# A change to a kernel

A Trainium2 kernel in raw Bass. Each change is traced through the code before it is run; then its result is given, and at the end why.

## The inputs

The reference program's inputs, by name, type and shape:

~~~text
x: float32 [2, 512, 512]
ctx_2048: float32 [2, 1024, 512]
mask_BxS2_bk0: bool [2, 1024]
mask_BxS2_ff1: float32 [2, 1024]
L0_attn_Wq: float32 [512, 512]
L0_attn_Wk: float32 [512, 512]
L0_attn_Wv: float32 [512, 512]
L0_attn_Wo: float32 [512, 512]
L0_ffn_gate_weight: float32 [16, 512]
L0_ffn_e_score_correction_bias: float32 [16]
L0_ffn_gate_proj: float32 [16, 352, 512]
L0_ffn_up_proj: float32 [16, 352, 512]
L0_ffn_down_proj: float32 [16, 512, 352]
L0_ffn_shared_gate_w: float32 [704, 512]
L0_ffn_shared_up_w: float32 [704, 512]
L0_ffn_shared_down_w: float32 [512, 704]
L1_attn_w_in: float32 [3072, 512]
L1_attn_w_out: float32 [512, 2048]
L1_attn_rms_w: float32 [512]
L1_xattn_Wq: float32 [512, 512]
L1_xattn_bq: float32 [512]
L1_xattn_Wk: float32 [512, 512]
L1_xattn_bk: float32 [512]
L1_xattn_Wv: float32 [512, 512]
L1_xattn_bv: float32 [512]
L1_xattn_Wqf: float32 [64, 32]
L1_xattn_Wkf: float32 [64, 32]
L1_xattn_Wo: float32 [512, 512]
L1_xattn_bo: float32 [512]
L1_ffn_w_shared1: float32 [512, 352]
L1_ffn_w_shared2: float32 [352, 512]
L1_ffn_w1: float32 [8, 512, 352]
L1_ffn_w2: float32 [8, 352, 512]
L1_ffn_w_router: float32 [512, 8]
~~~

## The kernel

This version passes the check below. Parts that the changes do not touch are left out, as marked.

~~~python
from contextlib import ExitStack
import concourse.bass as bass
from concourse import mybir
F32 = mybir.dt.float32
F32R = mybir.dt.float32r
BF16 = mybir.dt.bfloat16
I32 = mybir.dt.int32
U8 = mybir.dt.uint8
ALU = mybir.AluOpType
ACT = mybir.ActivationFunctionType
AX = mybir.AxisListType
P = 128
B, T, D = 2, 512, 512
NTOK = B * T
NT = NTOK // P
TT = T // P
KD = D // P
SC = 1024
CT = SC // P
INNER = 352
ITILES = [(0, 128), (128, 128), (256, 96)]
# ... lines 22 to 28 stand in the diff
    def plan(self, key, by=1):
        assert key not in self.value, key
        self.planned += by
        self.value[key], self.by[key] = self.planned, by
    def after(self, *key):
        return self.sem, self.value[key]
    def up(self, *key):
        step = 16 if self.by[key] >= 16 else 1
        self.raised[key] = self.raised.get(key, 0) + step
        assert self.raised[key] <= self.by[key], key
        return self.sem, step
# ... lines 40 to 42 left out
    def up(self):
        self.n += 1
        return self.sem, 1
    def now(self):
        return self.sem, self.n
class Kernel:
# ... lines 49 to 54 left out
        self.bank = [ctx.enter_context(nc.psum_tensor(f"bank{i}", [P, 512], F32)) for i in range(8)]
    def event(self, name, stage=""):
        name = name if name in SHARED or not stage else f"{stage}_{name}"
        if name not in self.signals:
            self.signals[name] = Signal(self.ctx.enter_context(self.nc.semaphore(name)))
        return self.signals[name]
# ... lines 61 to 102 left out
    def sb(self, name, shape, dt=F32, scope=None):
        return (scope or self.ctx).enter_context(self.nc.sbuf_tensor(name, [P] + list(shape), dt))
def product(pe, out, lhs, rhs, first=True, last=True, check=True):
    n = len(lhs)
    for i, ((lh, ll), (rh, rl)) in enumerate(zip(lhs, rhs)):
        for j, (a, b) in enumerate(((lh, rh), (lh, rl), (ll, rh))):
            m = pe.matmul(out, a, b, start=first and i == 0 and j == 0, stop=last and i == n - 1 and j == 2,
                          skip_group_check=not check)
    return m
def low_part(dve, lo, src, hi, scale=None, bias=None):
    hi = hi.bitcast(F32)
    if bias is not None:
        return dve.scalar_tensor_tensor(out=lo, in0=src, scalar=bias, in1=hi, op0=ALU.add, op1=ALU.subtract)
    if scale is not None:
        return dve.scalar_tensor_tensor(out=lo, in0=src, scalar=scale, in1=hi, op0=ALU.mult, op1=ALU.subtract)
    return dve.tensor_tensor(lo, src, hi, ALU.subtract)
class Norm:
    def __init__(self, k, name, sb, y=None, rms=None, banks=None):
# ... lines 121 to 161 left out
    def small(self, n, of=1):
        return self.k.bank[6][:, n * NT:(n + of) * NT]
    def dve_head(self):
        e, d = self.k.dve, self.k.d
        even, odd = self.stats[:, :, 1:3], self.stats[:, :, 4:6]
        half, sums, twice, var, dif, mean = (*(self.small(n) for n in (2, 3, 4, 5)), self.u[:, 0:NT], self.moments[:, :])
        e.wait_ge(*d.now())
        e.tensor_copy(half, even[:, :, 0]).then_inc(*d.up())
        e.tensor_copy(sums, even[:, :, 1]).then_inc(*d.up())
        e.wait_ge(*d.now())
        e.scalar_tensor_tensor(out=dif, in0=half, scalar=1.0, in1=odd[:, :, 0], op0=ALU.mult, op1=ALU.subtract).then_inc(
            *d.up())
        e.scalar_tensor_tensor(out=twice, in0=half, scalar=1.0, in1=odd[:, :, 0], op0=ALU.mult, op1=ALU.add).then_inc(*d.up())
        e.scalar_tensor_tensor(out=sums, in0=sums, scalar=1.0, in1=odd[:, :, 1], op0=ALU.mult, op1=ALU.add).then_inc(*d.up())
        e.scalar_tensor_tensor(out=half, in0=half, scalar=1.0, in1=odd[:, :, 0], op0=ALU.mult, op1=ALU.subtract).then_inc(
            *d.up())
        e.wait_ge(*d.now())
        e.scalar_tensor_tensor(out=dif, in0=half, scalar=D / 4.0, in1=dif, op0=ALU.mult, op1=ALU.mult).then_inc(*d.up())
# ... lines 180 to 196 left out
    def dve_low(self, i):
        e, ts, src = self.k.dve, slice(i * P, i * P + P), self._turned(i)
# ... lines 199 to 230 left out
    def act_tile(self, i):
        e, ts, src = self.k.act, slice(i * P, i * P + P), self._turned(i)
# ... lines 233 to 277 left out
    def pool_tile(self, i):
# ... lines 279 to 281 left out
        e.wait_ge(*self.s_y.after(self.name, i))
        m = e.tensor_scalar(X[:, i, :], X[:, i, :], self.ln[:, i:i + 1], self.shift[:, i:i + 1], ALU.mult, ALU.add)
        if i == NT - 1:
            m.then_inc(*self.s_x.up(self.name))
class Attention:
    SLOTS, SR, TR, OB = 3, 4, 3, 7
    E_AT = [0, 128, 384, 768]
    CHUNKS = [[(3, 0)], [(2, 0), (0, 384)], [(1, 0)]]
    P_AT = [0, 512, 1024, 896]
    TCHUNKS = [[(0, 0)], [(1, 0), (3, 384)], [(2, 0)]]
    P_CHUNK = [(0, 512), (512, 512), (1024, 256)]
    STEPS = 4
    def __init__(self, k, name, w_qkv, w_out, heads, qtiles, hd, rotary=None, rms=None):
        self.k, self.name, self.w_qkv, self.w_out = k, name, w_qkv, w_out
        self.heads, self.qtiles, self.hd, self.rotary = heads, qtiles, hd, rotary
        self.scale = float(hd) ** -0.5
        self.scope = s = ExitStack()
        sb = lambda nm, shape, dt=F32: k.sb(f"{name}_{nm}", shape, dt, s)
        self.kt, self.vt, self.wt = qtiles, qtiles + 1, qtiles + 2
        self.WH, self.WL = sb("WH", [2 * qtiles + 2, KD, P], F32R), sb("WL", [2 * qtiles + 2, KD, P], F32R)
        self.raw = sb("raw", [2, KD, P])
        self.QH, self.QL = sb("QH", [qtiles, NTOK], F32R), sb("QL", [qtiles, NTOK], F32R)
        if rotary is None:
            self.QS, self.KS = sb("QS", [heads, NTOK], F32R), sb("KS", [heads, NTOK], F32R)
# ... lines 306 to 312 stand in the diff
        self.top, self.total, self.inv = (sb(x, [self.SLOTS, 4]) for x in ("top", "total", "inv"))
# ... lines 314 to 316 left out
            self.zeros = sb("zeros", [D])
# ... lines 318 to 323 stand in the diff
        self.jobs = [(j,) + job for j in range(self.STEPS) for job in self.per_step]
        K, V = self.kt, self.vt
        if rotary is None:
            self.FIRST = [[("P", K, 0)], [("P", 0, 0)], [("P", V, 0)], [("T", 0)]]
            self.FILL = [[("P", K, 1), ("O", 2, -1), ("O", 3, -1)], [("P", 0, 1)], [("P", V, 1)],
# ... lines 329 to 333 left out
        else:
            self.FIRST = [[("P", K, 0)], [("P", 3, 0)], [("P", V, 0)], [("T", 0), ("P", 0, 0)]]
            self.FILL = [[("P", 1, 0)], [("P", 2, 0)], [("P", K, 1)], [("O", 4, -1), ("O", 5, -1)],
                         [("P", 3, 1)], [("O", 6, -1), ("O", 7, -1)], [("P", V, 1)], [("T", 1), ("P", 0, 1)],
                         [("P", 1, 1)], [("P", 2, 1)], [("P", K, 0, 1)], [("O", 0), ("O", 1)], [("P", 3, 0, 1)],
                         [("O", 2), ("O", 3)], [("P", V, 0, 1)], [("T", 0, 1), ("P", 0, 0, 1)]]
# ... lines 340 to 346 stand in the diff
    def fill(self, m):
        if m < 0:
            return [(x[0], 0) + x[1:] for x in self.FIRST[m - self.begin]] if m >= self.begin else []
        of, (j, n) = [], divmod(m, self.J)
# ... lines 351 to 364 left out
        (j, n), of = divmod(m, self.J), []
# ... lines 366 to 370 left out
    def plan(self):
        k, N = self.k, self.name
        sig = lambda x: k.event(x, "a")
# ... lines 374 to 376 left out
        self.s_stack = [[sig(f"stack{s}{part}") for part in range(2)] for s in range(2)]
        self.s_proj, self.s_vt, self.s_s, self.s_tp, self.s_av, self.s_out = map(sig, (
            "proj", "vt", "s", "tp", "av", "out"))
        self.s_whi, self.s_hi, self.s_vev, self.s_vhi, self.s_ex, self.s_phi, self.s_ohi, self.s_rhi = map(
            sig, ("whi", "hi", "vev", "vhi", "ex", "phi", "ohi", "rhi"))
# ... lines 382 to 387 stand in the diff
                self.loads.setdefault(m - (self.LEAD.get(x[1], 1) if m >= 0 else 1), []).append(x)
# ... lines 389 to 402 left out
        for m in self.loops:
# ... lines 404 to 441 left out
            if 0 <= m < self.M:
                j, b, r, h = self.jobs[m]
                for ci in range(3):
                    for s in (self.s_s, self.s_ex, self.s_tp, self.s_phi, self.s_plo):
                        s.plan((N, m, ci))
                    for i, _ in self.CHUNKS[ci]:
                        self.s_mx.plan((N, m, i))
                self.s_inv.plan((N, m))
# ... lines 450 to 458 stand in the diff
        if self.rotary is None:
            to, parts = (self.QS, (g, f, g)) if c < self.qtiles else (self.KS, (g, g, f))
            return [[(to[x * hd:(x + 1) * hd, h, a], part[ps, :]) for h, ps in heads for x, part in enumerate(parts)]
                    for heads in (self.head_rows[:2], self.head_rows[2:])]
        up, dn = slice(0, hd), slice(hd, P)
# ... lines 464 to 471 left out
        e, N = self.k.sp, self.name
# ... lines 473 to 499 left out
    def _move(self, e, x, half):
        event = self.s_stack[self.slot[x]][half]
        for to, of in self.moves(*x)[half]:
            e.dma_start(to.bitcast(F32), of.bitcast(F32)).then_inc(*event.up(self.name, *x))
    def _load(self, x):
# ... lines 505 to 507 left out
        src = (self.w_out[j, :, c - self.wt, :].rearrange("p (k n) -> p k n", k=KD) if c >= self.wt else
               self.w_qkv[j, :, c, :, :])
        e.dma_start(self.raw[:, r, :, :], src).then_inc(*self.s_w[r].up(self.name, j, c))
# ... lines 511 to 517 left out
    def pool(self, entry):
        e, N = self.k.pool, self.name
        if entry is not None:
            e.wait_ge(*entry)
        if self.rotary is None:
            e.memset(self.zeros[:, :], 0.0).then_inc(*self.k.s_zeros.up())
# ... lines 524 to 531 stand in the diff
                        channel_multiplier=1).then_inc(*self.s_zero.up(N))
        if self.rotary is not None:
            e.wait_ge(*self.norm.s_y.after(N, TT - 1))
        for x in self.split(self.begin - 1):
# ... lines 536 to 556 left out
    def _pool_weights(self, j, c):
        e, N = self.k.pool, self.name
        e.wait_ge(*self.s_whi.after(N, j, c))
        low_part(e, self.WL[:, c, :, :], self.raw[:, self.raw_slot[j, c], :, :], self.WH[:, c, :, :]).then_inc(
            *self.s_wlo.up(N, j, c))
    def act(self, entry):
# ... lines 563 to 568 stand in the diff
                self._act_weights(*x)
            if 2 <= m < self.M + 2:
                for ci, (at, size) in enumerate(self.P_CHUNK):
                    bank = self.k.bank[self.SR + (3 * (m - 2) + ci) % self.TR]
                    e.wait_ge(*self.s_tp.after(N, m - 2, ci))
                    e.activation(self.PH[m % 2][:, at:at + size], bank[:, 0:size], ACT.Copy).then_inc(
                        *self.s_phi.up(N, m - 2, ci))
            if 0 <= m < self.M:
                sl = m % self.SLOTS
                for ci, chunk in enumerate(self.CHUNKS):
                    e.wait_ge(*self.s_mx.after(N, m, chunk[-1][0]))
# ... lines 580 to 583 left out
                    x.then_inc(*self.s_ex.up(N, m, ci))
# ... lines 585 to 589 left out
            if m < 0:
                self.norm.act_tile(NT + m)
                for x in self.projected(m - 1):
                    if x in self.shared_moves:
                        e.wait_ge(*self.s_lo.after(N, *x))
# ... lines 595 to 605 stand in the diff
            s = self.slot[x]
            e.wait_ge(*self.s_p3.after(N, *x))
            e.activation(self.g[s], self.f[s].bitcast(F32), ACT.Copy,
                         scale=self.scale if x[1] < self.qtiles else 1.0).then_inc(*self.s_rhi.up(N, *x))
# ... lines 610 to 612 left out
    def _act_weights(self, j, c):
        e, N = self.k.act, self.name
# ... lines 615 to 618 left out
        e.activation(self.WH[:, c, :, :], self.raw[:, r, :, :], ACT.Copy).then_inc(*self.s_whi.up(N, j, c))
    def _act_fill(self, m):
        e, N = self.k.act, self.name
        for x in self.fill(m):
# ... lines 623 to 625 left out
            if x[0] == "T":
                _, j, b = x
                src = bank[:, :].rearrange("p (i c) -> p i c", i=TT)
                if j == 0 and b == 0:
# ... lines 630 to 636 stand in the diff
            e.wait_ge(*self.s_proj.after(N, j, c, b))
            for moved in self.free[x[1:]]:
                e.wait_ge(*moved)
            if c == self.vt:
                e.activation(self.staged[j, b], bank[:, :], ACT.Copy).then_inc(*self.s_vev.up(N, j, b))
                continue
            s = self.slot[x[1:]]
            if self.rotary is not None:
                e.activation(self.f[s].bitcast(F32), bank[:, :], ACT.Copy).then_inc(*self.s_hi.up(N, j, c, b))
            else:
                e.activation(self.g[s], bank[:, :], ACT.Copy, scale=self.scale if c < self.qtiles else 1.0).then_inc(
                    *self.s_hi.up(N, j, c, b))
    def dve(self, entry, loaded=None):
        e, N, X = self.k.dve, self.name, self.k.X
# ... lines 651 to 660 left out
        for m in self.loops:
            if m == self.M and self.rotary is None:
                e.wait_ge(*self.k.s_cleared.after())
            if 0 <= m < self.M:
                sl = m % self.SLOTS
                for ci, chunk in enumerate(self.CHUNKS):
                    bank = self.k.bank[self.score_bank[m, ci]]
                    e.wait_ge(*self.s_s.after(N, m, ci))
# ... lines 669 to 672 left out
                                               self.top[:, sl, i:i + 1]).then_inc(*self.s_mx.up(N, m, i))
            if 1 <= m <= self.M:
# ... lines 675 to 680 stand in the diff
                    e.wait_ge(*self.s_rhi.after(N, *x))
                    low_part(e, self.f[s], self.f[s].bitcast(F32), self.g[s],
                             scale=self.scale if x[1] < self.qtiles else None).then_inc(*self.s_lo.up(N, *x))
                for x in self.projected(m - 1):
                    self._dve_rotate(x)
            if 2 <= m < self.M + 2:
                for ci, (at, size) in enumerate(self.P_CHUNK):
                    bank = self.k.bank[self.SR + (3 * (m - 2) + ci) % self.TR]
                    e.wait_ge(*self.s_phi.after(N, m - 2, ci))
                    low_part(e, self.PL[m % 2][:, at:at + size], bank[:, 0:size],
                             self.PH[m % 2][:, at:at + size]).then_inc(*self.s_plo.up(N, m - 2, ci))
# ... lines 692 to 703 stand in the diff
        e.wait_ge(*self.s_turn[s].after(N, *x))
        e.tensor_tensor(f, f, self.cos_sin[:, 0, :], ALU.mult).then_inc(*self.s_p1.up(N, *x))
# ... lines 706 to 708 left out
    def _dve_fill(self, m):
        e, N, X = self.k.dve, self.name, self.k.X
        for x in self.fill(m):
            bank = self.k.bank[self.fill_bank[x]]
            if x[0] == "P":
# ... lines 714 to 718 left out
                low_part(e, self.f[s], bank[:, :], self.g[s], scale=self.scale if c < self.qtiles else None).then_inc(
                    *self.s_lo.up(N, j, c, b))
            elif x[0] == "T":
# ... lines 722 to 729 stand in the diff
                e.wait_ge(*self.s_out.after(N, j, g))
                if j:
# ... lines 732 to 738 left out
    def pe(self, entry):
        e, N = self.k.pe, self.name
        if entry is not None:
            e.wait_ge(*entry)
        emptied = {}
        self.norm.pe_half()
        for m in self.loops:
            if m == 0 and self.rotary is not None:
                self._pe_fill(m, emptied)
# ... lines 748 to 754 stand in the diff
                self.norm.pe_tile(NT + m)
                emptied[m % 4] = self.norm.s_lo.after(N, NT + m)
            if 3 <= m < self.M + 3:
                self._pe_values(m - 3, emptied)
    def _pe_fill(self, m, emptied):
        e, N, Q = self.k.pe, self.name, self.qtiles
        y = lambda kk, a: (self.k.YH[:, kk, a], self.k.YL[:, kk, a])
        for x in self.fill(m):
            bk = self.fill_bank[x]
            bank = self.k.bank[bk]
            if x[0] == "P":
# ... lines 766 to 771 left out
                product(e, bank[:, :], [(self.WH[:, c, kk, :], self.WL[:, c, kk, :]) for kk in range(KD)],
                        [y(kk, slice(b * T, b * T + T)) for kk in range(KD)]).then_inc(*self.s_proj.up(N, j, c, b))
# ... lines 774 to 785 left out
            else:
                _, j, g = x
                if bk in emptied:
                    e.wait_ge(*emptied[bk])
# ... lines 790 to 796 stand in the diff
                    *self.s_out.up(N, j, g))
                emptied[bk] = self.s_x.after(N, j, g)
    def _pe_scores(self, m, emptied):
        e, N = self.k.pe, self.name
        j, b, r, h = self.jobs[m]
        if h % (self.heads // 2) == 0:
            part = h // (self.heads // 2)
            e.wait_ge(*self.s_stack[self.slot[j, r, b]][part].after(N, j, r, b))
            if r == self.queries[0]:
                e.wait_ge(*self.s_stack[self.slot[j, self.kt, b]][part].after(N, j, self.kt, b))
        for ci, chunk in enumerate(self.CHUNKS):
# ... lines 808 to 811 left out
            for i, off in chunk:
# ... lines 813 to 816 left out
                else:
                    for x, keys in enumerate((self.KH, self.KL)):
                        t = e.matmul(bank[:, off:off + w], (self.QH, self.QL)[h][:, r, qs], keys[:, h, ks],
# ... lines 820 to 828 stand in the diff
            for sblk, off in chunk:
                for i in range(sblk, TT):
                    at = off + (i - sblk) * P
                    if ci == 0:
                        e.wait_ge(*self.s_nrm.after(N, m, i))
                    t = e.transpose(self.k.bank[bk][:, at:at + P],
                                    self.E[sl][:, self.E_AT[i] + sblk * P:self.E_AT[i] + (sblk + 1) * P],
                                    self.k.ident[:, :])
            t.then_inc(*self.s_tp.up(N, m, ci))
            emptied[bk] = self.s_plo.after(N, m, ci)
    def _pe_values(self, m, emptied):
        e, N = self.k.pe, self.name
# ... lines 841 to 859 stand in the diff
        self.scope.close()
        return self.s_x.after(self.name, self.STEPS - 1, NT - 1)
class Memory:
    HALF = CT // 2
    def __init__(self, k, ctxT, ctx_rows, mask):
        self.k, self.ctxT, self.rows, self.mask = k, ctxT, ctx_rows, mask
        self.scale = float(D) ** -0.5
        self.scope = s = ExitStack()
        sb = lambda nm, shape, dt=F32: k.sb(f"m_{nm}", shape, dt, s)
# ... lines 869 to 874 left out
        self.PH, self.PL = [sb(f"PH{i}", [SC], F32R) for i in range(2)], [sb(f"PL{i}", [SC], F32R) for i in range(2)]
# ... lines 876 to 878 left out
        sig = lambda x: k.event(x, "m")
# ... lines 880 to 910 left out
    def sp(self, entry):
# ... lines 912 to 916 left out
        for b in range(B):
# ... lines 918 to 924 left out
            e.dma_start(self.rraw[:, :, :], self.rows[b]).then_inc(*self.s_r.up(b))
# ... lines 926 to 947 left out
    def _context_low(self, e, b, which, event):
        for kk in which:
            e.wait_ge(*self.s_chi.after(b, kk))
            low_part(e, self.CL[:, kk, :], self.craw[:, kk, :], self.CH[:, kk, :]).then_inc(*event.up(b, kk))
    def _rows_low(self, e, b, which, event):
        for c in which:
            e.wait_ge(*self.s_rhi.after(b, c))
            low_part(e, self.RL[:, c, :], self.rraw[:, c, :], self.RH[:, c, :]).then_inc(*event.up(b, c))
    def act(self, entry):
# ... lines 957 to 964 left out
        for n in range(NT + 2):
            if n == TT:
                self._context_high(1)
            if 1 <= n <= NT:
                i = n - 1
                for h in range(2):
# ... lines 971 to 973 left out
                    e.activation(self.PH[i % 2][:, h * 512:h * 512 + 512], self.k.bank[4 + h][:, :], ACT.Copy).then_inc(
# ... lines 975 to 985 left out
    def _context_high(self, b):
# ... lines 987 to 989 left out
        for kk in range(KD):
# ... lines 991 to 994 left out
            e.activation(self.CH[:, kk, :], self.craw[:, kk, :], ACT.Copy).then_inc(*self.s_chi.up(b, kk))
    def _rows_high(self, b):
# ... lines 997 to 1000 left out
        for c in range(CT):
            e.activation(self.RH[:, c, :], self.rraw[:, c, :], ACT.Copy).then_inc(*self.s_rhi.up(b, c))
# ... lines 1003 to 1033 left out
    def _dve_top(self, n):
# ... lines 1035 to 1041 left out
        e.tensor_scalar(nb, nb, self.scale, None, ALU.mult).then_inc(*self.s_nb.up(n))
    def _dve_weights(self, i):
        e, d, inv = self.k.dve, self.k.d, self.inv[:, i:i + 1]
        for h in range(2):
            a = slice(h * 512, h * 512 + 512)
            e.wait_ge(*self.s_phi.after(i, h))
            low_part(e, self.PL[i % 2][:, a], self.k.bank[4 + h][:, :], self.PH[i % 2][:, a]).then_inc(*self.s_plo.up(i, h))
# ... lines 1049 to 1073 left out
        emptied = {}
# ... lines 1075 to 1089 left out
        e, b, bk = self.k.pe, i // TT, 6 + i % 2
# ... lines 1091 to 1093 left out
        if bk in emptied:
# ... lines 1095 to 1099 left out
        emptied[bk] = self.s_x.after(i)
    def _pe_transposes(self, i, emptied):
        e = self.k.pe
        e.wait_ge(*self.s_ex.after(i, 1))
        for h in range(2):
            if 4 + h in emptied:
                e.wait_ge(*emptied[4 + h])
            for c in range(self.HALF):
                at = (h * self.HALF + c) * P
                m = e.transpose(self.k.bank[4 + h][:, c * P:(c + 1) * P], self.E[i % 2][:, at:at + P], self.k.ident[:, :])
            m.then_inc(*self.s_tp.up(i, h))
            emptied[4 + h] = self.s_plo.after(i, h)
# ... lines 1112 to 1128 left out
    def freed(self):
        raw = [self.s_clo_pool.after(B - 1, KD - 1), self.s_clo_dve.after(B - 1, KD - 2)]
        rows = [self.s_rlo_pool.after(B - 1, CT - 2), self.s_rlo_dve.after(B - 1, CT - 1)]
# ... lines 1132 to 1135 left out
class Mixture:
    XB, OB, UB, DB = 3, 2, 3, 3
# ... lines 1138 to 1142 left out
        sb = lambda nm, shape, dt=F32: k.sb(f"{name}_{nm}", shape, dt, s)
        self.sb = sb
# ... lines 1145 to 1152 left out
        self.rows = [sb(f"row{i}", [D])[:, :] for i in range(NT)]
# ... lines 1154 to 1163 left out
        self.bs, self.sc, self.den = sb("bs", [R]), sb("sc", [NT, R]), sb("den", [NT])
# ... lines 1165 to 1171 left out
        self.first, self.last = NT, NT + self.NR - 1
# ... lines 1173 to 1180 left out
        at = self.taken[where]
# ... lines 1182 to 1199 left out
    def plan(self):
        k, N = self.k, self.name
        sig = lambda x: k.event(x, "f")
# ... lines 1203 to 1216 left out
        self.s_across, self.s_turned = sig("across"), sig("turned")
# ... lines 1218 to 1272 left out
    def sp(self, entry):
        e, N = self.k.sp, self.name
        e.wait_ge(*entry)
        e.dma_start(self.rw[:, :, :], self.router.rearrange("(k p) n -> p k n", p=P)).then_inc(*self.s_router.up(N))
        if self.bias is not None:
            e.dma_start(self.bs[:, :], self.bias.rearrange("(a n) -> a n", a=1).broadcast_to([P, self.R])).then_inc(
                *self.s_bias.up(N))
        for n in range(self.first - 2, self.last + 3):
# ... lines 1281 to 1289 left out
            if i >= 0:
                e.wait_ge(*self.s_ev.after(N, self.first + i))
                e.dma_start(self.k.table[i * P:i * P + P, :], self.ob[i % self.OB]).then_inc(
# ... lines 1293 to 1296 left out
    def _stored(self, i):
        e, N = self.k.sp, self.name
        e.wait_ge(*self.s_kept[i % self.OB].after(N, i))
        e.sem_inc(*self.s_stored.up(N, i))
    def pool(self, entry):
        e, N, W = self.k.pool, self.name, len(self.experts)
# ... lines 1303 to 1313 left out
        for i, half in enumerate(self.halves()):
# ... lines 1315 to 1321 left out
        for j in range(self.top):
# ... lines 1323 to 1325 left out
            for i in range(NT):
                e.indirect_dma_start(out=self.k.table[0:self.NR * P, :],
                                     out_offset=bass.IndirectOffsetOnAxis(ap=self.idx[:, j, i:i + 1], axis=0),
                                     in_=self.rows[i], in_offset=None).then_inc(*self.s_sent[j].up(N))
# ... lines 1330 to 1392 left out
        e, N = self.k.pool, self.name
# ... lines 1394 to 1400 left out
        e, N, x = self.k.pool, self.name, self.experts[w]
# ... lines 1402 to 1406 left out
    def _up(self, w):
        e, N, b = self.k.pool, self.name, self.buffer(w)
# ... lines 1409 to 1411 left out
        low_part(e, self.UL[:, b, :, :], self.uraw[:, :, :], self.UH[:, b, :, :]).then_inc(*self.s_ulo.up(N, w))
# ... lines 1413 to 1415 left out
        e, N, b = self.k.pool, self.name, self.down_buffer(w)
# ... lines 1417 to 1421 left out
        for half in self.halves():
# ... lines 1423 to 1426 left out
    def act(self, entry):
        e, N, bank = self.k.act, self.name, self.k.bank
        e.wait_ge(*entry)
        e.wait_ge(*self.s_router.after(N))
        e.activation(self.RH[:, :, :], self.rw[:, :, :], ACT.Copy).then_inc(*self.s_rhi.up(N))
# ... lines 1432 to 1454 left out
    def _act_logits(self, b):
        e, N = self.k.act, self.name
        e.wait_ge(*self.s_across.after(N, b))
        e.activation(self.ob[b][0:self.R, :], self.k.bank[4 + b][0:self.R, :], ACT.Copy).then_inc(*self.s_turned.up(N, b))
    def _act_rows(self, i):
        e, N = self.k.act, self.name
        e.wait_ge(*self.s_xt.after(N, i))
        if i >= 1:
            e.wait_ge(*(self.s_u if self.gated else self.s_g).after(N, self.first + i - 1))
        e.activation(self.XH[:, :, :], self.k.bank[0][:, :].rearrange("p (c t) -> p c t", c=KD), ACT.Copy).then_inc(
            *self.s_xhi.up(N, i))
    def _act_first(self):
        e, N, db = self.k.act, self.name, self.down_buffer(0)
        e.wait_ge(*self.s_down.after(N, 0))
        for i, (ps, ks) in enumerate(self.halves()):
            e.activation(self.DH[ps, db, ks, :], self.draw[ps, ks, :], ACT.Copy).then_inc(*self.s_dhi_act.up(N, i))
    def _transposed(self):
        src = self.k.bank[1][:, 0:3 * P].rearrange("p (c t) -> p c t", c=3)
# ... lines 1473 to 1475 left out
    def dve(self, entry):
        e, N, X, bank = self.k.dve, self.name, self.k.X, self.k.bank
        e.wait_ge(*entry)
        e.wait_ge(*self.s_rhi.after(N))
        low_part(e, self.RL[:, :, :], self.rw[:, :, :], self.RH[:, :, :]).then_inc(*self.s_rlo.up(N))
# ... lines 1481 to 1521 left out
        e, N = self.k.dve, self.name
# ... lines 1523 to 1525 left out
    def _evict(self, n):
        e, N, X = self.k.dve, self.name, self.k.X
# ... lines 1528 to 1534 left out
        else:
            if i >= self.OB:
                e.wait_ge(*self.s_kept[i % self.OB].after(N, i - self.OB))
            e.tensor_copy(self.ob[i % self.OB], self.k.bank[self.out_bank(n)][:, :]).then_inc(*self.s_ev.up(N, n))
    def _add(self, j, i):
        e, N, X = self.k.dve, self.name, self.k.X
# ... lines 1541 to 1572 left out
    def _largest(self, v, above):
        e, d, R, top = self.k.dve, self.k.d, self.R, self.top
        best, nth, both = self.banked(0, 384, [NT, 8]), self.banked(7, 256, [NT, R]), self.banked(7, 384, [NT, R])
        of, equal = self.scratched("of", "early", [NT]), self.scratched("equal", "early", [NT, R])
# ... lines 1577 to 1600 left out
    def _route(self):
        e, d, N, R = self.k.dve, self.k.d, self.name, self.R
# ... lines 1603 to 1614 left out
        if self.bias is not None:
            G, TOPG, factor = self.groups, 2, 2.5
            S_ = R // G
            bs, cb, gb = self.banked(0, 144, [R]), self.banked(0, 160, [NT, R]), self.banked(0, 288, [NT, G])
# ... lines 1619 to 1684 left out
        end, before, place = late("end", [R]), early("before", [R]), late("place", [NT, R])
# ... lines 1686 to 1757 left out
        e, d, N, R, NR = self.k.dve, self.k.d, self.name, self.R, self.NR
# ... lines 1759 to 1781 left out
        e, N, bank = self.k.pe, self.name, self.k.bank
# ... lines 1783 to 1786 left out
        emptied = {i: self.norm.s_lo.after(N, NT - 4 + i) for i in range(4)}
        emptied.update({4 + b: self.s_turned.after(N, b) for b in range(B)})
        emptied[7] = self.s_routed.after(N)
        at = {}
# ... lines 1791 to 1810 left out
        e, N = self.k.pe, self.name
# ... lines 1812 to 1817 left out
        emptied[0] = self.s_xlo.after(N, i)
    def _pe_logits(self, i):
        e, N, R = self.k.pe, self.name, self.R
# ... lines 1821 to 1829 left out
        e, N, R = self.k.pe, self.name, self.R
# ... lines 1831 to 1837 left out
        e, N, R = self.k.pe, self.name, self.R
# ... lines 1839 to 1847 left out
        emptied[0] = self.s_place.after(N)
    def _weights_at(self, n, at):
        e, N = self.k.pe, self.name
# ... lines 1851 to 1866 left out
        at[n] = (reg, bass.ds((v + self.turn) % self.UB, 1), bass.ds((v + self.turn) % self.DB, 1))
    def _pe_up(self, n, at, emptied):
        e, N, bank = self.k.pe, self.name, self.k.bank
# ... lines 1870 to 1887 left out
        e, N, bk = self.k.pe, self.name, self.out_bank(n)
# ... lines 1889 to 1896 left out
        if bk in emptied:
# ... lines 1898 to 1903 left out
        emptied[bk] = self.s_ev.after(N, n)
# ... lines 1905 to 1909 left out
class Linear:
    HN, HD, FD = 16, 32, 64
    G, VA, NP = P // 32, 33, 8
    PAIRS = {5: (0, 1, 2), 6: (3, 4, 5), 7: (6, 7)}
    def __init__(self, k, t, free):
# ... lines 1915 to 1917 left out
        sb = lambda nm, shape, dt=F32: k.sb(f"lin_{nm}", shape, dt, s)
# ... lines 1919 to 1928 left out
        self.bq, self.bk, self.bv, self.bo = sb("bq", [KD]), sb("bk", [KD]), sb("bv", [D]), sb("bo", [D])
# ... lines 1930 to 1947 left out
        sig = lambda x: k.event(x, "l")
# ... lines 1949 to 1954 left out
        self.s_kvhi, self.s_qhi, self.s_qfhi, self.s_ohi = map(sig, ("kvhi", "qhi", "qfhi", "ohi"))
        self.s_wlo_dve, self.s_clo_dve, self.s_klo, self.s_v, self.s_kf, self.s_vlo, self.s_kflo = map(
            sig, ("wlo_dve", "clo_dve", "lo", "v", "kf", "vlo", "kflo"))
        self.s_acc, self.s_kvlo, self.s_qlo, self.s_qflo, self.s_o, self.s_olo, self.s_x = map(
            sig, ("acc", "kvlo", "qlo", "qflo", "o", "olo", "x"))
# ... lines 1960 to 2059 left out
        for event, which in ((self.s_clo_pool, self.pools(b, h)), (self.s_clo_dve, range(KD))):
# ... lines 2061 to 2099 left out
        e, bank = self.k.act, self.k.bank
# ... lines 2101 to 2181 left out
        e, d, bank, X = self.k.dve, self.k.d, self.k.bank, self.k.X
# ... lines 2183 to 2255 left out
        e, bank = self.k.dve, self.k.bank
        before = (b, i - 1) if i else (b - 1, CT - 1)
# ... lines 2258 to 2292 left out
        e, bank = self.k.pe, self.k.bank
        e.wait_ge(*entry)
        emptied = {}
# ... lines 2296 to 2341 left out
        e, bank = self.k.pe, self.k.bank
# ... lines 2343 to 2349 left out
        emptied[4] = self.s_v.after(b, i)
# ... lines 2351 to 2363 left out
    def _pe_contract(self, b, i, emptied):
        e, bank, VA = self.k.pe, self.k.bank, self.VA
        e.wait_ge(*self.s_vlo.after(b, i))
        e.wait_ge(*self.s_kflo.after(b, i, 1))
        for r, ps in self.PAIRS.items():
# ... lines 2369 to 2373 left out
            for d, p in enumerate(ps):
                fs, at = slice(p * P, p * P + P), d * 4 * VA
                both = self.vHL[i % 2][:, :, 2 * p:2 * p + 2, :].rearrange("p x h e -> p x (h e)")
                e.matmul(bank[r][:, at:at + 4 * VA], self.kfH[i % 2][:, fs], both, start=False, stop=False,
                         skip_group_check=True)
                m = e.matmul(bank[r][:, at:at + 2 * VA], self.kfL[i % 2][:, fs], both[:, 0, :], start=False, stop=False,
                             skip_group_check=True)
# ... lines 2381 to 2391 left out
        emptied[r] = self.s_qlo.after(b, c)
# ... lines 2393 to 2417 left out
    def _pe_transposes(self, b, i, emptied):
        e, r = self.k.pe, i % 2
        e.wait_ge(*self.s_o.after(b, i, 1))
        e.wait_ge(*emptied[r])
        for c in range(KD):
            m = e.transpose(self.k.bank[r][:, c * P:(c + 1) * P], self.o[i % 2][:, c * P:(c + 1) * P], self.k.ident[:, :])
        m.then_inc(*self.s_ot.up(b, i))
        emptied[r] = self.s_olo.after(b, i)
# ... lines 2426 to 2434 left out
        emptied[r] = self.s_x.after(b, i)
    def freed(self):
        queries = [self.s_q.after(B - 1, KD - 1)]
# ... lines 2438 to 2441 left out
def program(nc, t):
    with ExitStack() as ctx:
# ... lines 2444 to 2446 left out
        k.ident, k.identb = k.sb("ident", [P]), k.sb("identb", [P], BF16)
# ... lines 2448 to 2455 left out
        rows = lambda x: x.rearrange("b (t p) d -> p (b t) d", p=P)
# ... lines 2457 to 2469 left out
        entry = None
# ... lines 2471 to 2512 left out
    cut = [slice(j * P, j * P + P) for j in range(4)]
# ... lines 2514 to 2529 left out
    up = np.stack(two(i["L0_ffn_shared_up_w"]) + list(i["L0_ffn_up_proj"]))
# ... lines 2531 to 2561 left out
~~~

## The check

Each version is built for the chip and then run in the instruction-level simulator with its race detector on. The run must end, and the outputs must be finite and agree with the reference within bounds. A version can fail by a data race, a semaphore race, a deadlock, NaN or inf, wrong values, a read of memory that it has not written, or a refusal by the build. The simulator fills memory that was never written with NaN and refuses most reads of bytes that still belong to an earlier tile.

## Change 1, to the kernel above

~~~diff
--- before.py
+++ after.py
@@ -22,7 +22,7 @@
 LN_EPS, RMS_EPS = 1e-5, 1e-6
 MASKED, HUGE = -1e30, 3e38
 SHARED = {"w", "whi", "wlo", "chi", "clo_pool", "clo_dve", "proj", "hi", "lo", "vhi", "vlo", "zero", "out", "ohi", "olo",
-          "x", "tp", "rhi", "rlo", "vt", "s", "av", "g", "u", "ht", "xt", "x_in0", "x_in1", "x_in2"}
+          "x", "tp", "rhi", "rlo", "across", "z", "folded", "ohi", "vt", "s", "av", "g", "u", "ht", "xt", "x_in0", "x_in1", "x_in2"}
 class Signal:
     def __init__(self, sem):
         self.sem, self.value, self.by, self.planned, self.raised = sem, {}, {}, 0, {}
@@ -306,7 +306,7 @@
         else:
             self.KH, self.KL = sb("KH", [heads, NTOK], F32R), sb("KL", [heads, NTOK], F32R)
             self.cos_sin = sb("cos_sin", [2, T])
-        self.VH, self.VL = sb("VH", [heads, NT, P], F32R), sb("VL", [heads, NT, P], F32R)
+        self.V, self.Z, self.across = sb("V", [heads, NT, P], F32R), sb("Z", [T], F32R), sb("across", [P], F32R)
         self.E = [sb(f"E{i}", [1280]) for i in range(self.SLOTS)]
         PHL = sb("PHL", [4, 1280], F32R)
         self.PH, self.PL = [PHL[:, i, :] for i in range(2)], [PHL[:, 2 + i, :] for i in range(2)]
@@ -318,6 +318,8 @@
         self.norm = Norm(k, name, lambda nm, shape: sb(f"n_{nm}", shape),
                          [self.E[i][:, a * D:(a + 1) * D] for i in range(self.SLOTS) for a in range(2)], rms)
         self.head_rows = [(h, slice(h * hd, h * hd + hd)) for h in range(heads)]
+        self.low_rows = [slice((h * hd + P // 2) % P, (h * hd + P // 2) % P + hd) for h in range(heads)]
+        self.half_rows = [slice(0, P // 2), slice(P // 2, P)]
         self.queries = [qtiles - 1] + list(range(qtiles - 1))
         self.per_step = [(b, r, h) for b in range(B) for r in self.queries for h in range(heads)]
         self.J = len(self.per_step)
@@ -340,7 +342,7 @@
             self.SPLIT = {4: (K, 1), 5: (self.wt, 0), 6: (self.wt + 1, 0), 7: (self.wt + 2, 0), 8: (self.wt + 3, 0),
                           9: (3, 1), 10: (V, 1), 11: (0, 1), 12: (1, 1), 13: (2, 1)}
             self.LEAD = {}
-        self.begin, self.M = -len(self.FIRST), len(self.jobs)
+        self.begin, self.M, self.last_out = -len(self.FIRST), len(self.jobs), None
         self.VALUES = -2
         self.loops = range(self.begin, self.M + max(n for n, of in enumerate(self.FILL) for x in of if x[-1] == -1) + 1)
         self.plan()
@@ -382,6 +384,8 @@
         self.s_lo, self.s_vlo, self.s_mx, self.s_inv, self.s_plo, self.s_x, self.s_olo, self.s_p1, self.s_p3 = map(
             sig, ("lo", "vlo", "mx", "inv", "plo", "x", "olo", "p1", "p3"))
         self.s_zero, self.s_wlo, self.s_p2, self.s_nrm = map(sig, ("zero", "wlo", "p2", "nrm"))
+        self.s_across, self.s_z, self.s_folded = map(sig, ("across", "z", "folded"))
+        self.s_across.plan((N,))
         self.loads = {}
         for m in [self.begin - 1] + list(self.loops):
             for x in self.split(m):
@@ -450,9 +454,14 @@
                 for i in range(TT):
                     self.s_nrm.plan((N, m, i))
                 self.s_av.plan((N, m))
+                if self.completes(h) is not None:
+                    for s in (self.s_z, self.s_folded, self.s_olo):
+                        s.plan((N, j, r, b, self.completes(h)))
                 if h == self.heads - 1:
                     self.s_ohi.plan((N, j, r, b))
-                    self.s_olo.plan((N, j, r, b))
+    def completes(self, h):
+        n = self.heads // 2
+        return h // n if h % n == n - 1 else None
     def moves(self, j, c, b):
         s, hd, a = self.slot[j, c, b], self.hd, slice(b * T, b * T + T)
         f, g = self.f[s], self.g[s]
@@ -524,8 +533,7 @@
         else:
             e.memset(self.KL[:, :, :].bitcast(F32), 0.0)
         e.memset(self.causal[:, :], 0.0).then_inc(*self.k.g.up())
-        for z in (self.VH, self.VL):
-            e.memset(z[:, :, :, :].bitcast(F32), 0.0)
+        e.memset(self.V[:, :, :, :].bitcast(F32), 0.0)
         last = self.causal[:, T - P:T]
         e.wait_ge(*self.k.g.now())
         e.affine_select(out=last, in_=last, compare_op=ALU.is_ge, fill=MASKED, base=0, pattern=[[-1, P]],
@@ -563,6 +571,11 @@
         e, N = self.k.act, self.name
         if entry is not None:
             e.wait_ge(*entry)
+        if entry is None:
+            e.wait_ge(*self.k.event("ident").after())
+        for to, of in zip(self.half_rows, self.half_rows[::-1]):
+            m = e.activation(self.across[:, to], self.k.ident[:, of], ACT.Copy)
+        m.then_inc(*self.s_across.up(N))
         self.norm.act_half(self._act_first_weights)
         for m in self.loops:
             for x in self.split(m):
@@ -595,11 +608,27 @@
                         self._move(e, x, 1)
             if self.rotary is not None and m == self.VALUES:
                 self._act_rotated(m - 1)
-            if 3 <= m < self.M + 3 and self.jobs[m - 3][3] == self.heads - 1:
-                j, b, r, h = self.jobs[m - 3]
-                e.wait_ge(*self.s_av.after(N, m - 3))
-                e.activation(self.QH[:, r, b * T:b * T + T], self.k.bank[self.OB][:, :], ACT.Copy).then_inc(
-                    *self.s_ohi.up(N, j, r, b))
+            if 3 <= m < self.M + 3:
+                self._act_out(m - 3)
+    def _act_out(self, m):
+        e, N = self.k.act, self.name
+        j, b, r, h = self.jobs[m]
+        half = self.completes(h)
+        if half is None:
+            return
+        to, at = self.QH[:, r, b * T:b * T + T], (N, j, r, b)
+        e.wait_ge(*self.s_av.after(N, m))
+        if half == 0:
+            e.activation(to, self.k.bank[self.OB][:, :], ACT.Copy).then_inc(*self.s_z.up(*at, 0))
+            return
+        if self.last_out is not None:
+            e.wait_ge(*self.s_olo.after(*self.last_out, 1))
+        self.last_out = at
+        e.activation(self.Z[:, :], self.k.bank[self.OB][:, :], ACT.Copy).then_inc(*self.s_z.up(*at, 1))
+        e.wait_ge(*self.s_folded.after(*at, 0))
+        e.wait_ge(*self.s_z.after(*at, 1))
+        rows = self.half_rows[1]
+        e.activation(to[rows, :], self.Z[rows, :].bitcast(F32), ACT.Copy).then_inc(*self.s_ohi.up(*at))
     def _act_rotated(self, m):
         e, N = self.k.act, self.name
         for x in self.projected(m):
@@ -630,7 +659,7 @@
                     e.wait_ge(*self.s_zero.after(N))
                 e.wait_ge(*self.s_vt.after(N, j, b))
                 for h, cs in self.head_rows:
-                    i = e.activation(self.VH[:, h, b * TT:b * TT + TT, cs], src[:, :, cs], ACT.Copy, scale=1.0)
+                    i = e.activation(self.V[:, h, b * TT:b * TT + TT, cs], src[:, :, cs], ACT.Copy, scale=1.0)
                 i.then_inc(*self.s_vhi.up(N, j, b))
                 continue
             _, j, c, b = x
@@ -675,6 +704,8 @@
                 sl = (m - 1) % self.SLOTS
                 e.wait_ge(*self.s_ex.after(N, m - 1, 2))
                 e.reciprocal(self.inv[:, sl, :], self.total[:, sl, :]).then_inc(*self.s_inv.up(N, m - 1))
+            if 4 <= m < self.M + 4:
+                self._dve_out(m - 4)
             if self.rotary is not None:
                 for x in self.projected(m - 2):
                     s = self.slot[x]
@@ -692,12 +723,18 @@
             self._dve_fill(m)
             if m < 0:
                 self.norm.dve_rest(NT + m)
-            if 3 <= m < self.M + 3 and self.jobs[m - 3][3] == self.heads - 1:
-                j, b, r, h = self.jobs[m - 3]
-                a = slice(b * T, b * T + T)
-                e.wait_ge(*self.s_ohi.after(N, j, r, b))
-                low_part(e, self.QL[:, r, a], self.k.bank[self.OB][:, :], self.QH[:, r, a]).then_inc(
-                    *self.s_olo.up(N, j, r, b))
+    def _dve_out(self, m):
+        e, N = self.k.dve, self.name
+        j, b, r, h = self.jobs[m]
+        half = self.completes(h)
+        if half is None:
+            return
+        at, a, rows = (N, j, r, b, half), slice(b * T, b * T + T), self.half_rows[half]
+        e.wait_ge(*self.s_folded.after(*at))
+        if half:
+            e.wait_ge(*self.s_ohi.after(N, j, r, b))
+        low_part(e, self.QL[rows, r, a], self.k.bank[self.OB][rows, :], self.QH[rows, r, a]).then_inc(
+            *self.s_olo.up(*at))
     def _dve_rotate(self, x):
         e, N, s = self.k.dve, self.name, self.slot[x]
         f, g = self.f[s].bitcast(F32), self.g[s].bitcast(F32)
@@ -722,8 +759,8 @@
                 _, j, b = x
                 src, bs = bank[:, :].rearrange("p (i c) -> p i c", i=TT), slice(b * TT, b * TT + TT)
                 e.wait_ge(*self.s_vhi.after(N, j, b))
-                for h, cs in self.head_rows:
-                    i = low_part(e, self.VL[:, h, bs, cs], src[:, :, cs], self.VH[:, h, bs, cs], scale=1.0)
+                for (h, cs), ls in zip(self.head_rows, self.low_rows):
+                    i = low_part(e, self.V[:, h, bs, ls], src[:, :, cs], self.V[:, h, bs, cs], scale=1.0)
                 i.then_inc(*self.s_vlo.up(N, j, b))
             else:
                 _, j, g = x
@@ -748,7 +785,11 @@
             if 0 <= m < self.M:
                 self._pe_scores(m, emptied)
             if 2 <= m < self.M + 2:
-                self._pe_transposes(m - 2, emptied)
+                self._pe_transposes(m - 2, [0], emptied)
+            if 4 <= m < self.M + 4:
+                self._pe_fold(m - 4)
+            if 2 <= m < self.M + 2:
+                self._pe_transposes(m - 2, [1, 2], emptied)
             if m or self.rotary is None:
                 self._pe_fill(m, emptied)
             if m < 0:
@@ -790,7 +831,7 @@
                 if g == 0:
                     e.wait_ge(*self.s_wlo.after(N, j, self.wt + Q - 1))
                 if g % TT == 0:
-                    e.wait_ge(*self.s_olo.after(N, j, self.queries[-1], g // TT))
+                    e.wait_ge(*self.s_olo.after(N, j, self.queries[-1], g // TT, 1))
                 a = slice(g * P, g * P + P)
                 product(e, bank[:, :], [(self.QH[:, r, a], self.QL[:, r, a]) for r in range(Q)],
                         [(self.out_weights(self.WH, r), self.out_weights(self.WL, r)) for r in range(Q)]).then_inc(
@@ -820,9 +861,22 @@
                                      start=x == 0, stop=x == 1)
             t.then_inc(*self.s_s.up(N, m, ci))
             emptied[bk] = self.s_mx.after(N, m, chunk[-1][0])
-    def _pe_transposes(self, m, emptied):
+    def _pe_fold(self, m):
+        e, N = self.k.pe, self.name
+        j, b, r, h = self.jobs[m]
+        half = self.completes(h)
+        if half is None:
+            return
+        at = (N, j, r, b, half)
+        if m < self.heads // 2:
+            e.wait_ge(*self.s_across.after(N))
+        e.wait_ge(*self.s_z.after(*at))
+        e.matmul(self.k.bank[self.OB][:, :], self.across[:, :], self.Z[:, :] if half else self.QH[:, r, b * T:b * T + T],
+                 start=False, stop=True, skip_group_check=True).then_inc(*self.s_folded.up(*at))
+    def _pe_transposes(self, m, chunks, emptied):
         e, N, sl = self.k.pe, self.name, m % self.SLOTS
-        for ci, chunk in enumerate(self.TCHUNKS):
+        for ci in chunks:
+            chunk = self.TCHUNKS[ci]
             bk = self.SR + (3 * m + ci) % self.TR
             if bk in emptied:
                 e.wait_ge(*emptied[bk])
@@ -841,19 +895,21 @@
         j, b, r, h = self.jobs[m]
         if r == self.queries[0] and h == 0:
             e.wait_ge(*self.s_vlo.after(N, j, b))
-        if h == 0 and self.OB in emptied:
-            e.wait_ge(*emptied[self.OB])
+        n = self.heads // 2
+        bk = self.OB
+        if h % n == 0 and bk in emptied:
+            e.wait_ge(*emptied[bk])
         for ci, chunk in enumerate(self.TCHUNKS):
             e.wait_ge(*self.s_plo.after(N, m, ci))
             for sblk, _ in chunk:
                 a = slice(self.P_AT[sblk], self.P_AT[sblk] + T - sblk * P)
-                t = product(e, self.k.bank[self.OB][:, sblk * P:T],
-                            [(self.VH[:, h, b * TT + sblk, :], self.VL[:, h, b * TT + sblk, :])],
-                            [(self.PH[m % 2][:, a], self.PL[m % 2][:, a])],
-                            first=h == 0 and sblk == 0, last=h == self.heads - 1 and ci == 2)
+                for x, part in enumerate((self.PH, self.PL)):
+                    t = e.matmul(self.k.bank[bk][:, sblk * P:T], self.V[:, h, b * TT + sblk, :], part[m % 2][:, a],
+                                 start=h % n == 0 and sblk == 0 and x == 0,
+                                 stop=h % n == n - 1 and ci == 2 and x == 1)
         t.then_inc(*self.s_av.up(N, m))
-        if h == self.heads - 1:
-            emptied[self.OB] = self.s_olo.after(N, j, r, b)
+        if self.completes(h) is not None:
+            emptied[bk] = self.s_olo.after(N, j, r, b, h // n)
     def projections_done(self):
         return self.s_proj.after(self.name, *[x[1:] for m in self.loops for x in self.fill(m) if x[0] == "P"][-1])
     def end(self):
~~~

### Trace

1. The diff, hunk by hunk.
- SHARED gains "across", "z", "folded" and a second "ohi".
- VH and VL become one V. Z (`[T]`) and across (`[P]`) are added.
- `low_rows`, `half_rows` and `last_out` are added.
- s_across, s_z and s_folded are created. s_olo is keyed by half and planned twice per (j, r, b). `completes` is added.
- The Pool memset covers V only.
- ACT builds across at its start. `_act_out` replaces the ohi block.
- The V copy and the V low part go to one tile.
- DVE gets `_dve_out(m - 4)` early in the loop, and the old block at the loop end goes.
- PE splits the transposes into [0] and [1, 2], with `_pe_fold(m - 4)` between.
- The output product waits on olo with half 1. `_pe_values` resets bank 7 once per half.

2. Shapes. The head ranges imply hd=32, heads=4 without rotary and hd=64, heads=2 with it. For hd=64, low_rows are 64..128 and 0..64. For hd=32 they are 64..96, 96..128, 0..32 and 32..64. Each ls is the head's cs moved by 64, inside the tile and disjoint from it. Bytes shrink: VL frees at least 2·8·128·4 = 8192, while Z and across add 2048 + 512.

3. Does the arithmetic hold? Half 0 leaves high-V sums in rows 0..63 of bank 7 and low-V sums in rows 64..127. `across[:, to]` takes `ident[:, of]`, so column c has its one at row (c+64)%128. The fold adds QH's row (c+64)%128 to row c: rows 0..63 become high + low. QH rows 0..63 hold the rounded high sum, and QL = bank − QH holds the rest, including the low sum. Half 1 mirrors this in rows 64..127. The two matmuls V·PH and V·PL cover all products. Values agree with the reference.

4. Does the fold really accumulate? The first matmul of a half is sblk 0, x=0, `start=True`, over columns 0..511. The Trainium skill's PSUM page says a later matmul without first_mm adds where the written bit is set. All 512 columns on all quadrants are set, so the fold with `start=False` adds. At h=n the start clears them again, after `emptied[bk]` = olo of half 0. DVE has then read rows 0..63.

5. First trips, rotary (n=1). Job 0: PE loop 3 does values(0), and ACT at the end of loop 3 writes QH and raises z(0). PE loop 4: scores(4), transposes(2) chunk 0, fold(0) waits across and z, raises folded; then chunks 1, 2, fill, values(1), which waits olo(half 0). DVE loop 4 runs `_dve_out(0)` after the maxima of job 4 and inv(3), and needs only folded. ACT at the end of loop 4 takes values(1) into Z, waits folded(half 0), already raised in PE loop 4, and raises ohi. PE loop 5 folds job 1, DVE loop 5 subtracts. No cycle among these.

6. Could a transpose before the fold wait on the DVE work after `_dve_out`? Banks are 4..6, and chunk 0 of job m−2 waits plo of job m−3 chunk 0, in DVE loop m−1. It also waits nrm(m−2), raised by Pool in lines left out. Its inputs inv and ex belong to loops before m. The remaining Pool order is not printed; the printed part shows no return edge.

7. Non-rotary (n=2). Half 0 completes at job 1: values in loop 4, fold and `_dve_out` in loop 5, values(2) at the end of loop 5 waits olo. `m < self.heads // 2` admits jobs 0 and 1, and completes(0) is None, so the across wait is taken at job 1. Rotary takes it at job 0. The first reader of across is ordered in both.

8. Does the earlier QH write hit live queries? With rotary, head 0 reads QH and head 1 reads QL. ACT writes QH of job m after av(m), loop m+3; PE issued scores(m+1) in loop m+1, and matmuls complete in program order by the Trainium skill's TensorE page. DVE writes QL rows 0..63 after folded, later still. Both heads' scores are done.

9. Does it hit output products of the previous step? Rotary O groups 6, 7 sit at n=5; that QH is reloaded by moves that already had to follow them. Non-rotary O 2, 3 of step j−1 sit at n=0, and the half-0 write of b=0 comes after av at n=4. For b=1 the av of its half 0 is at n=8, later than any fill with −1. Closed by PE order and the s_av wait.

10. The new olo is one loop later. Rotary b=0 ends at job 7: fold and `_dve_out` in loop 11. O 0 is at n=11, where `_pe_fill` follows `_pe_fold(7)`, and DVE subtracts before its own fill. b=1: job 15, loop 19, n=3, just where O 4 stands. The old values(15) in loop 18 followed that loop's fill, so no schedule could have placed O earlier. The rotary loops end at M+5, and fold(M−1) needs M+3. The non-rotary tail is left out, but its last O had to come at n=3 or later, which also reaches M+3.

11. Z reuse. ACT waits `s_olo.after(*self.last_out, 1)` before writing Z. That olo follows folded, hence the PE read. `Z[rows]` is read by ACT after its own s_z wait. QH rows 64.. are overwritten only after folded half 0, so the fold's read is done.

12. Bank 7 users once the values start: PE values, ACT copy after av, PE fold after z, DVE after folded, PE again after olo. ACT's second copy reads Z, not the bank, so ACT and DVE never meet there.

13. Shared semaphores. z rises on ACT only, folded on PE only, olo on DVE in job order as planned. across is raised by ACT in attention and apparently by PE in Mixture. PE waits attention's value before reaching Mixture; ACT waits both Mixture values in `_act_logits` before a later attention increment. Every increment of across follows the waits of the former ones.

14. V's writers: Pool zeros, ACT cs after s_zero, DVE ls after vhi; PE reads it after vlo. Unwritten columns stay zero, since both steps use the same columns. The fold's operands are F32R, written by ACT; DVE operands start at partition 0 or 64 together, with one PSUM input. All legal.

15. `k.event("ident").after()` needs a plan under the empty key in left-out lines; s_zeros and s_cleared use the same form. A later attention relies on its entry.

16. Weighing: no fault stands. The riskiest new access is the second half's `start=True` into bank 7 while DVE reads the folded sum, closed by `emptied[bk] = self.s_olo.after(N, j, r, b, h // n)`. Residual risk lies in the Pool order and in the ident event. The forecast is a pass.

Verdict before the run: it passes the check (chance of passing: 80 in 100).

### Result

The version passed the check. It also gave the right result on a Trainium2 chip.

## Why change 1 passed

A near version deadlocked:

~~~text
DeadlockException: Deadlock detected!
simulate(): machine quiescent with 53 timeline(s) still parked — deadlock:
  core 0 I-1414: parked on SemWait { wait: SyncWait { sync_type: semaphore, id: 143, ant_name: Some("ohi"), wait_mode: sem_ge_imm, wait_value: Some(2), wait_reg: None }, receive_overhead_ns: 7 }
  core 0 I-160: parked on SemWait { wait: SyncWait { sync_type: semaphore, id: 145, ant_name: Some("lo"), wait_mode: sem_ge_imm, wait_value: Some(7), wait_reg: None }, receive_overhead_ns: 0 }
  core 0 I-2407: parked on SemWait { wait: SyncWait { sync_type: semaphore, id: 151, ant_name: Some("olo"), wait_mode: sem_ge_imm, wait_value: Some(2), wait_reg: None }, receive_overhead_ns: 29 }
[cut]
~~~

From that version to this one (the hunks that bear on the fault; 3 others are left out):

~~~diff
--- before.py
+++ after.py
@@ -456,6 +456,8 @@
                 self.s_av.plan((N, m))
                 if self.completes(h) is not None:
-                    for s in (self.s_z, self.s_folded, self.s_ohi, self.s_olo):
+                    for s in (self.s_z, self.s_folded, self.s_olo):
                         s.plan((N, j, r, b, self.completes(h)))
+                if h == self.heads - 1:
+                    self.s_ohi.plan((N, j, r, b))
     def completes(self, h):
         n = self.heads // 2
@@ -618,14 +620,14 @@
         e.wait_ge(*self.s_av.after(N, m))
         if half == 0:
-            e.activation(to, self.k.bank[self.OB[0]][:, :], ACT.Copy).then_inc(*self.s_z.up(*at, 0))
+            e.activation(to, self.k.bank[self.OB][:, :], ACT.Copy).then_inc(*self.s_z.up(*at, 0))
             return
         if self.last_out is not None:
             e.wait_ge(*self.s_olo.after(*self.last_out, 1))
         self.last_out = at
-        e.activation(self.Z[:, :], self.k.bank[self.OB[1]][:, :], ACT.Copy).then_inc(*self.s_z.up(*at, 1))
+        e.activation(self.Z[:, :], self.k.bank[self.OB][:, :], ACT.Copy).then_inc(*self.s_z.up(*at, 1))
         e.wait_ge(*self.s_folded.after(*at, 0))
         e.wait_ge(*self.s_z.after(*at, 1))
         rows = self.half_rows[1]
-        e.activation(to[rows, :], self.Z[rows, :].bitcast(F32), ACT.Copy).then_inc(*self.s_ohi.up(*at, 1))
+        e.activation(to[rows, :], self.Z[rows, :].bitcast(F32), ACT.Copy).then_inc(*self.s_ohi.up(*at))
     def _act_rotated(self, m):
         e, N = self.k.act, self.name
@@ -731,6 +733,6 @@
         e.wait_ge(*self.s_folded.after(*at))
         if half:
-            e.wait_ge(*self.s_ohi.after(*at))
-        low_part(e, self.QL[rows, r, a], self.k.bank[self.OB[half]][rows, :], self.QH[rows, r, a]).then_inc(
+            e.wait_ge(*self.s_ohi.after(N, j, r, b))
+        low_part(e, self.QL[rows, r, a], self.k.bank[self.OB][rows, :], self.QH[rows, r, a]).then_inc(
             *self.s_olo.up(*at))
     def _dve_rotate(self, x):
~~~

The change most easily breaks in the count of "ohi". A whole query tile has one rounding that DVE waits for on "ohi", in half 1: `_act_out` raises `self.s_ohi.up(*at)` once, because half 0 returns after raising z. The version plans it once too, under `if h == self.heads - 1:`, and `_dve_out` waits for it only `if half:`. Planned value and raised value therefore agree: 1 for the first tile.

The near version put `self.s_ohi` in the tuple planned for each completing half. Half 0 took value 1 and half 1 value 2, yet ACT raised only the key ending in 1, so the first tile brought the semaphore to 1. DVE's wait for half 1 asked for 2. The message names exactly that: "ohi", `sem_ge_imm`, value 2. The parked wait on "olo" for 2 follows, since that increment is DVE's own next `low_part`; "lo" at 7 is likely further work behind the same stop. The rule comes from the code: `plan` advances the value for every key, `up` only adds a step.

The near version also used one bank per half, `self.OB[0]` and `self.OB[1]`. The message does not point there. Bank 7 alone is kept safe by `emptied[bk] = self.s_olo.after(N, j, r, b, h // n)`.

The trace in hindsight. Steps 5, 11 and 12 carry the pass: the chain av, z, folded, olo has no cycle and orders bank 7. None counted the plans of "ohi" against its raises, the point on which the near version fell; step 5 only says ACT "raises ohi", and step 13 leaves that semaphore out. Step 9 is wrong in "at n=8": the printed fills imply one query tile and step 2 gives four heads, so J is 8 and n runs 0 to 7; loop 8 is n=0 of the next step. The columns differ there (b=1 against groups 2 and 3 of b=0), so its conclusion stands. Step 14 speaks of "both steps", but `STEPS = 4`; the column ranges depend on the head alone, so its conclusion stands too. Steps 6, 10, 13 and 15 rested partly on left-out lines: Pool order, the non-rotary fills, Mixture's PE, the ident event. The pass settles these in the simulator; the chip run gave the right result.

To carry over. When a change splits one result into halves on counted semaphores, match each planned key with raises that add up to what it plans, since a key planned and never raised lifts every later wait above the count that its own raise brings.
